# A change to a kernel

A Trainium2 kernel in raw Bass. Each change is traced through the code before it is run; then its result is given, and at the end why.

## The inputs

From the reference program:

~~~python
kernel_name = 'mk_macaron_d1_jaxref_r8_17dc33'
~~~

The reference program's inputs, by name, type and shape:

~~~text
L0_attn_x: float32 [8, 512, 128]
L0_attn_W_attn: float32 [384, 128]
L0_attn_W_proj: float32 [128, 128]
L0_attn_lora_attn_A: float32 [128, 64]
L0_attn_lora_attn_B: float32 [64, 384]
L0_attn_lora_proj_A: float32 [128, 64]
L0_attn_lora_proj_B: float32 [64, 128]
L0_attn_bn_gamma: float32 [384]
L0_attn_bn_beta: float32 [384]
L0_ffn_gate_w: float32 [32, 128]
L0_ffn_gate_up_w: float32 [32, 128, 128]
L0_ffn_down_w: float32 [32, 128, 64]
~~~

## The kernel

This version passes the check below. Parts that the changes do not touch are left out, as marked.

~~~python
from contextlib import ExitStack
import numpy as np
import concourse.bass as bass
from concourse import mybir
F32 = mybir.dt.float32
F32R = mybir.dt.float32r
ALU = mybir.AluOpType
ACT = mybir.ActivationFunctionType
AX_X = mybir.AxisListType.X
P = 128
TILES = 4
CHUNK = TILES * P
CHUNKS = 8
EXPERTS = 32
# ... lines 15 to 18 left out
MASKED = -1e30
# ... lines 20 to 28 left out
        self.ahead, self.main = ahead, main
def after(eng, sem, value):
    if not isinstance(value, int) or value > 0:
        eng.wait_ge(sem, value)
def hold(eng, sem, value):
    if isinstance(value, int):
        after(eng, sem, value)
    else:
        eng.wait_ge(sem, value)
        eng.nop(nofuse=True)
def rows(x_sb, c):
    return x_sb[:, TILES * c:TILES * c + TILES, :] if isinstance(c, int) else x_sb[:, bass.ds(TILES * c, TILES), :]
def setup_phase(ctx, nc, d, w, x_sb, bank, qkv):
    def sem(name):
        return ctx.enter_context(nc.semaphore(name))
# ... lines 44 to 66 left out
    const_step = sem("const_step")
# ... lines 68 to 70 left out
    steps = {"gate": -1, "gu0": -1, "gu1": 0, "dn0": 1, "gu2": 2, "lora": 3, "gu3": 4, "dn1": 5, "gu4": 6,
# ... lines 72 to 75 left out
    def sync(sp):
# ... lines 77 to 83 left out
        sp.dma_start(x_sb[:, 0:TILES, :], d["x"][0].rearrange("(n p) h -> p n h", p=P)).then_inc(x_in[0], 16)
        gu(0)
        gu(1)
        sp.dma_start(x_sb[:, TILES:2 * TILES, :], d["x"][1].rearrange("(n p) h -> p n h", p=P)).then_inc(x_in[1], 16)
# ... lines 88 to 99 left out
    def loads(act):
        act.dma_start(gate_nat, d["gate"]).then_inc(gate_in, 16)
        for dst, src in ((attn_nat, d["W_attn"].rearrange("(m p) c -> p m c", p=P)), (proj_nat, d["W_proj"]),
# ... lines 103 to 105 left out
            act.dma_start(dst, src).then_inc(small_in, 16)
# ... lines 107 to 111 left out
    def scalar(act, name):
        act.wait_ge(turned, number[name])
        if name[:2] == "gu":
            for t, hi, lo in halves(int(name[2])):
                i = act.activation(hi, t, ACT.Copy)
        elif name[:2] == "dn":
            q = int(name[2])
            i = act.activation(w["d_hi"][:, 4 * q:4 * q + 4, :].rearrange("p a b -> p (a b)"), b, ACT.Copy)
        elif name == "gate":
            i = act.activation(w["r_hi"][:], b[:, 0:EXPERTS], ACT.Copy)
        elif name == "lora":
            act.activation(la_at, b[0:EDIM, 0:P], ACT.Copy)
            i = act.activation(lp_at, b[0:EDIM, P:2 * P], ACT.Copy)
        elif name == "attn":
            act.activation(w["gamma_beta"][:], b[:, 3 * P:3 * P + 6], ACT.Copy)
            i = act.activation(w["qkv_t"][:], b[:, 0:3 * P], ACT.Copy)
        elif name == "delta":
            i = act.activation(delta, b[:, 0:3 * P], ACT.Copy)
        elif name == "projm":
            i = act.activation(projm_t, b[:, 0:P], ACT.Copy)
        elif name == "comb":
            i = act.activation(w["out_t"][:], b[:, 0:P], ACT.Copy)
        i.then_inc(copied, 1)
    def vector(dve, name):
        dve.wait_ge(copied, number[name])
        if name[:2] == "gu":
            for t, hi, lo in halves(int(name[2])):
                i = dve.tensor_tensor(lo, t, hi.bitcast(F32), ALU.subtract)
        elif name[:2] == "dn":
            q = int(name[2])
            s = slice(4 * q, 4 * q + 4)
            i = dve.tensor_tensor(w["d_lo"][:, s, :].rearrange("p a b -> p (a b)"), b,
                                  w["d_hi"][:, s, :].bitcast(F32).rearrange("p a b -> p (a b)"), ALU.subtract)
        elif name == "gate":
            i = dve.tensor_tensor(w["r_lo"][:], b[:, 0:EXPERTS], w["r_hi"][:].bitcast(F32), ALU.subtract)
        elif name == "delta":
            qkv_t = w["qkv_t"][:].rearrange("c (r j) -> c r j", j=3)
            i = dve.tensor_tensor(qkv_t, delta.rearrange("c (j r) -> c r j", j=3), qkv_t, ALU.add)
        else:
            i = dve.memset(w["nothing"][:], 0.0)
        i.then_inc(passed, 1)
    def gpsimd(pool):
        pool.memset(w["ident"][:], 0.0).then_inc(const_step, 1)
        pool.wait_ge(const_step, 1)
        pool.affine_select(out=w["ident"][:], in_=w["ident"][:], compare_op=ALU.not_equal, fill=1.0, base=0,
# ... lines 157 to 167 stand in the diff
        ident = w["ident"]
        if name == "gate":
            pe.wait_ge(const_step, 2)
            pe.wait_ge(gate_in, 16)
        after(pe, passed, number[name] - 1)
        if name[:2] == "gu":
            q = int(name[2])
            pe.wait_ge(gu_in[q], 16)
            for j in range(4):
                i = pe.transpose(b[:, j * P:j * P + P], gu_nat[:, 4 * q + j, :], ident[:])
        elif name[:2] == "dn":
            q = int(name[2])
            pe.wait_ge(dn_in[q], 16)
            for e in range(4):
                n = 4 * q + e
                i = pe.transpose(b[:, e * P:e * P + P], dn_nat[:, n * P:n * P + P], ident[:])
        elif name == "gate":
            i = pe.transpose(b[:, 0:EXPERTS], gate_nat, ident[0:EXPERTS, 0:EXPERTS])
        elif name == "lora":
            pe.wait_ge(small_in, 16 * 8)
            pe.transpose(b[0:EDIM, 0:P], la_a, ident[:])
            i = pe.transpose(b[0:EDIM, P:2 * P], lp_a, ident[:])
        elif name == "attn":
            for m in range(3):
                pe.transpose(b[:, m * P:m * P + P], attn_nat[:, m, :], ident[:])
            i = pe.transpose(b[:, 3 * P:3 * P + 6], bn_nat, ident[0:6, 0:6])
        elif name == "delta":
            for j in range(3):
                i = pe.matmul(b[:, j * P:j * P + P], la_b[:, j * P:j * P + P], la_at, start=True, stop=True)
        elif name == "projm":
            pe.matmul(b[:, 0:P], proj_nat, ident[:], start=True, stop=False)
            i = pe.matmul(b[:, 0:P], lp_b, lp_at, start=False, stop=True)
        elif name == "comb":
            i = pe.matmul(b[:, 0:P], proj_nat, projm_t, start=True, stop=True)
        i.then_inc(turned, 1)
    setup = Phase(tensor, scalar, vector, gpsimd, sync)
    setup.steps, setup.loads, setup.x_in, setup.const_step = steps, loads, x_in, const_step
    return setup
def ffn_buffers(ctx, nc):
    def sb(name, shape, dt=F32):
        return ctx.enter_context(nc.sbuf_tensor(name, shape, dt))
# ... lines 209 to 214 stand in the diff
    return dict(
        ln_f=ln_set("lnf"), ln_q=ln_set("lnq"),
        x_t=sb("x_t", [P, 2, 2, CHUNK], F32R),
        comb_t=sb("comb_t", [EXPERTS, CHUNK]),
        share=sb("share", [P, 2, GROUP, CHUNK]),
        scaled=sb("scaled", [P, 2, CHUNK]), hid=sb("hid", [P, 2, CHUNK]),
# ... lines 221 to 231 stand in the diff
    hid_hi, hid_lo, y_sb, top, wsum, winv = buf["hid_hi"], buf["hid_lo"], buf["y_sb"], buf["top"], buf["wsum"], buf["winv"]
    logits, rest, z, chosen, th = buf["logits"], buf["rest"], buf["z"], buf["chosen"], buf["th"]
    den, den_inv, num, wt, wn = buf["den"], buf["den_inv"], buf["num"], buf["wt"], buf["wn"]
    if qkv:
        x2_t, v_t = qkv["x2_t"], qkv["v_t"]
# ... lines 237 to 247 left out
    y_made = sem("y_made")
    misc_ready = sem("misc_ready")
    misc_read = sem("misc_read")
# ... lines 251 to 263 left out
    proj_stats_made = sem("proj_stats_made")
    stored = sem("stored")
    GATE_BANK, UP_BANK, Y_BANK, MISC_BANK = 0, 2, 4, 7
# ... lines 267 to 275 stand in the diff
        if not isinstance(c, int):
            return True
        return c >= 1 if step[2] == PREV else c <= CHUNKS - 2
    def before(c):
        if isinstance(c, int) and c < 1:
            return 0 if c < 0 else N_NEXT
        if isinstance(c, int) and c == CHUNKS:
            return before(c - 1) + N_PREV
        return 2 * N_NEXT + (c - 1) * (N_NEXT + N_PREV)
    def count(name, c):
        return before(c) + ([s[0] for s in STEPS if there(s, c)].index(name) + 1)
    def on_chunks(eng, slot):
        for p in range(PAIRS):
            slot(0, 0, p)
        with eng.Fori(0, (CHUNKS - 2) // UNROLL) as k:
# ... lines 291 to 293 left out
        for p in range(PAIRS):
            slot(CHUNKS - 1, (CHUNKS - 1) % 2, p)
    def steps_at(c, p, late):
# ... lines 297 to 305 stand in the diff
        return isinstance(c, int) and c == 0
    def tensor(pe):
        ident = w["ident"]
        def three(dst, hi, lo, x_hi, x_lo, start, stop):
            pe.matmul(dst, hi, x_hi, start=start, stop=False)
            pe.matmul(dst, hi, x_lo, start=False, stop=False)
            return pe.matmul(dst, lo, x_hi, start=False, stop=stop)
        def down(c, p):
            g = PAIRS * c + p
            if p == 0:
                after(pe, y_made, c)
            after(pe, hi_made, g + 1)
            after(pe, lo_made, g + 1)
            b = p % HSPLIT
            three(y_bank, w["d_hi"][:, p, :], w["d_lo"][:, p, :], hid_hi[:, b, :], hid_lo[:, b, :],
# ... lines 321 to 328 stand in the diff
                    last = pe.transpose(misc[:, i * P:i * P + P], y_sb[:, i * P:i * P + P], ident[:])
            elif name in ("turn_x", "turn_n"):
                ln, k = (ln_f, c + 2) if name == "turn_x" else (ln_q, c)
                after(pe, ln["xn_made"], k)
                for i in range(TILES):
                    last = pe.transpose(misc[:, i * P:i * P + P], ln["xn"][:, i, :], ident[:])
            elif name == "route":
                for i in range(TILES):
                    s = slice(i * P, i * P + P)
                    o = misc[:, i * EXPERTS:(i + 1) * EXPERTS]
                    pe.matmul(o, x_t[:, nxt, 0, s], w["r_hi"][:], start=True, stop=False)
                    pe.matmul(o, x_t[:, nxt, 1, s], w["r_hi"][:], start=False, stop=False)
# ... lines 341 to 347 stand in the diff
                    last = pe.transpose(misc[0:EXPERTS, i * P:i * P + P], wn[:, i, :], ident[:])
            elif name == "turn_v":
                for i in range(TILES):
                    last = pe.transpose(misc[:, i * P:i * P + P], v_t[:, i * P:i * P + P], ident[:])
            last.then_inc(misc_ready, 1)
        def slot(c, par, p):
# ... lines 354 to 356 left out
            if p == 0:
                after(pe, misc_read, before(c))
            after(pe, scaled_made, g - 1)
            three(bank[:, UP_BANK + b, :], w["u_hi"][:, p, :], w["u_lo"][:, p, :],
                  x_hi, x_lo, True, True).then_inc(up_ready, 1)
            after(pe, hid_made, g - 1)
            three(bank[:, GATE_BANK + b, :], w["g_hi"][:, p, :], w["g_lo"][:, p, :],
# ... lines 364 to 372 left out
        def ahead(*names):
            for name in names:
                if name in SETUP:
                    setup.tensor(pe, name)
                else:
                    step(name, -1, 1)
# ... lines 379 to 384 left out
        return Parts(ahead, main)
    def scalar(act):
        def copy_y(c):
            after(act, down_done, PAIRS * c)
            if isinstance(c, int) and c == CHUNKS:
                act.wait_ge(misc_ready, count("add", c - 1))
            act.activation(y_sb[:], y_bank, ACT.Copy).then_inc(y_made, 1)
        def read(name, c, par):
            n = count(name, c)
            nxt = 1 - par
            if name == "turn_x":
                after(act, misc_ready, n)
                act.activation(x_t[:, nxt, 0, :], misc, ACT.Copy).then_inc(misc_half, 1)
            elif name == "turn_w":
                after(act, misc_ready, n)
                after(act, comb_stored, 16 * (c + 1))
                act.activation(comb_t[:], misc[0:EXPERTS, :], ACT.Copy).then_inc(misc_read, 1)
            elif name == "turn_n":
                after(act, misc_ready, n)
# ... lines 404 to 414 stand in the diff
                               ACT.Copy).then_inc(misc_read, 1)
        def split_hi(g, p):
# ... lines 417 to 422 stand in the diff
        def slot(c, par, p):
            g = PAIRS * c + p
            for name in setup_at(c, p - 1):
                setup.scalar(act, name)
            for name in steps_at(c, p, 1):
# ... lines 428 to 435 stand in the diff
            if not (is_first(c) and p == 0):
                split_hi(g - 1, (p - 1) % PAIRS)
        def ahead(*names):
# ... lines 439 to 444 stand in the diff
                    read(name, -1, 1)
        def main():
# ... lines 447 to 452 stand in the diff
    def vector(dve):
        def ln_stats(ln, chunk, k, also=None):
            if also is not None:
                hold(dve, misc_read, also)
            elif setup and isinstance(chunk, int) and chunk < 2:
                dve.wait_ge(setup.x_in[chunk], 16)
            x = rows(x_sb, chunk)
            for i in range(TILES):
                last = dve.bn_stats(ln["stats"][:, i, :], x[:, i, :])
            last.then_inc(ln["stats_made"], 1)
            hold(dve, ln["stats_made"], k + 1)
# ... lines 464 to 476 stand in the diff
                for i in range(TILES):
                    last = dve.match_replace(rest[:, i, :], top[:, i, :], logits[:, i, :], MASKED)
                last.then_inc(rest_made, 1)
# ... lines 480 to 482 left out
            after(dve, misc_ready, count("route", c))
            dve.tensor_copy(logits[:].rearrange("p a b -> p (a b)"),
                            misc[:, 0:TILES * EXPERTS]).then_inc(misc_read, 1)
            hold(dve, misc_read, count("route", c))
            for i in range(TILES):
                last = dve.max(top[:, i, :], logits[:, i, :])
            last.then_inc(top_made, 1)
            after(dve, top_made, k + 1)
            dve.tensor_tensor(z[:], logits[:], top[:, :, 0:1].to_broadcast([P, TILES, EXPERTS]),
                              ALU.subtract).then_inc(z_made, 1)
        def weigh(c, part):
            k = c + 1
            if part == 0:
                after(dve, th_made, k + 1)
                dve.tensor_scalar(den[:], th[:], -1.0, 1.0, ALU.mult, ALU.add).then_inc(den_made, 1)
                after(dve, chosen_made, k + 1)
                dve.scalar_tensor_tensor(out=num[:], in0=th[:], scalar=1.0, in1=chosen[:],
# ... lines 500 to 512 stand in the diff
                dve.scalar_tensor_tensor(out=wn[:], in0=wt[:], scalar=0.5,
                                         in1=winv[:].to_broadcast([P, TILES, EXPERTS]),
                                         op0=ALU.mult, op1=ALU.mult).then_inc(wn_made, 1)
        def read(name, c, par):
            n = count(name, c)
            nxt = 1 - par
            if name == "add":
                x = rows(x_sb, c - 1)
                after(dve, misc_ready, n)
                dve.tensor_tensor(x, misc.rearrange("p (a b) -> p a b", a=TILES), x,
                                  ALU.add).then_inc(misc_read, 1)
            elif name == "turn_x":
                after(dve, misc_half, c + 2)
                dve.tensor_tensor(x_t[:, nxt, 1, :], misc, x_t[:, nxt, 0, :].bitcast(F32),
                                  ALU.subtract).then_inc(misc_read, 1)
            elif name == "route":
                pick(c, 0)
            elif name in ("q", "k", "v"):
                m = "qkv".index(name)
# ... lines 532 to 538 stand in the diff
            for name in setup_at(c, p - 1):
                setup.vector(dve, name)
            for name in steps_at(c, p, 1):
                read(name, c, par)
            follows = not isinstance(c, int) or c < CHUNKS - 1
            if follows and p == 0:
# ... lines 545 to 561 stand in the diff
            after(dve, up_ready, g + 1)
            after(dve, hid_made, g - 1)
            dve.tensor_tensor(scaled[:, b, :], bank[:, UP_BANK + b, :],
                              share[:, p // GROUP % 2, p % GROUP, :], ALU.mult).then_inc(scaled_made, 1)
            after(dve, scaled_made, g + 1)
            after(dve, silu_made, g + 1)
            after(dve, lo_made, g - 1)
            dve.tensor_tensor(hid[:, b, :], bank[:, GATE_BANK + b, :], scaled[:, b, :],
                              ALU.mult).then_inc(hid_made, 1)
# ... lines 571 to 581 stand in the diff
                    pick(-1, 1)
                elif name in SETUP:
                    setup.vector(dve, name)
                else:
                    read(name, -1, 1)
        def main():
            on_chunks(dve, slot)
# ... lines 589 to 595 stand in the diff
    def gpsimd(pool):
        def rstd(ln, k):
            after(pool, ln["mv_made"], k + 1)
# ... lines 599 to 610 stand in the diff
                               hid_hi[:, p % HSPLIT, :].bitcast(F32), ALU.subtract).then_inc(lo_made, 1)
        def ahead():
            rstd(ln_f, 0)
        def main():
            on_chunks(pool, slot)
            if qkv:
                rstd(ln_q, CHUNKS - 1)
        return Parts(ahead, main)
    def sync(sp):
        def send_comb(k, par):
            hold(sp, misc_read, count("turn_w", k - 1))
            sp.dma_start(comb_d[par], comb_t[:]).then_inc(comb_stored, 16)
        def spread(c, par, q):
            if q == 0:
                hold(sp, comb_stored, 16 * (c + 1))
            hold(sp, scaled_made, PAIRS * c + GROUP * (q - 1))
# ... lines 627 to 630 left out
        def store(c):
            hold(sp, misc_read, count("add", c))
            dst = out[c - 1] if isinstance(c, int) else out[bass.ds(c - 1, 1)].rearrange("a t h -> (a t) h")
            sp.dma_start(dst.rearrange("(n p) h -> p n h", p=P), rows(x_sb, c - 1)).then_inc(stored, 16)
        def chunk(c, par):
# ... lines 636 to 657 left out
    phase.misc_read, phase.steps, phase.proj_stats_made = misc_read, before(CHUNKS) + N_PREV, proj_stats_made
    return phase
def attention_phase(ctx, nc, w, x_sb, bank, buf, qkv, before_it):
    def sb(name, shape, dt=F32):
        return ctx.enter_context(nc.sbuf_tensor(name, shape, dt))
    def sem(name):
        return ctx.enter_context(nc.semaphore(name))
# ... lines 665 to 673 left out
    out_v = sb("out_v", [P, P])
    shift_row = sb("shift_row", [P, P])
    q_n, k_n, y_sb = qkv["x2_t"], qkv["v_t"], buf["y_sb"]
# ... lines 677 to 686 left out
    shift_made = sem("shift_made")
# ... lines 688 to 697 left out
    y_ready = sem("y_ready")
    y_made = sem("y_made")
# ... lines 700 to 715 stand in the diff
        return not isinstance(b, int) or b + 1 < CHUNKS
    def has_last(b):
# ... lines 718 to 726 stand in the diff
        def turn(b, j):
            if j == 0:
                after(pe, exp_made, TILES * b + TILES)
            after(pe, (even_made, odd_made)[j % 2], 2 * b + j // 2)
            for i in range(j, TILES):
                last = pe.transpose(bank[:, T_BANK + j % 2, i * P:i * P + P], probs[:, i, j * P:j * P + P],
                                    w["ident"][:])
            last.then_inc(t_ready, 1)
        def scores(b, i):
# ... lines 736 to 740 left out
            if i:
                pe.matmul(bank[:, i, 0:i * P], q_n[:, i * P:n], k_n[:, 0:i * P], start=True, stop=True)
            pe.matmul(bank[:, i, i * P:n], q_n[:, i * P:n], k_n[:, i * P:n], start=True, stop=False)
            pe.matmul(bank[:, i, i * P:n], w["ident_b"][:], w["causal_b"][:], start=False,
                      stop=True).then_inc(s_ready, 1)
        def part(b):
            if runs(b):
                turn(b, 0)
# ... lines 749 to 757 stand in the diff
                scores(b + 1, 0)
                scores(b + 1, 1)
            if runs(b):
                turn(b, 2)
                turn(b, 3)
# ... lines 763 to 780 stand in the diff
        def exps(b, i):
            after(act, low_made, TILES * b + i + 1)
# ... lines 783 to 785 left out
            act.activation(probs[:, i, 0:n], bank[:, i, 0:n], ACT.Exp, scale=-1.0, bias=low[:, i:i + 1],
                           accum_out=psum_row[:, i:i + 1]).then_inc(exp_made, 1)
        def odd(b, j):
            after(act, t_ready, TILES * b + j + 1)
            after(act, y_ready, b)
            act.activation(probs_t[:, j, j * P:CHUNK], bank[:, T_BANK + 1, j * P:CHUNK],
                           ACT.Copy).then_inc(odd_made, 1)
        def part(b):
            if scored(b):
                hold(act, s_ready, TILES * (b + 1))
                act.activation(q_n[:], flat(qkv["q"], b + 1), ACT.Identity, scale=q_scale[:],
                               bias=q_shift[:]).then_inc(q_made, 1)
            if runs(b):
                odd(b, 1)
            if scored(b):
                exps(b + 1, 0)
                exps(b + 1, 1)
            if runs(b):
                odd(b, 3)
            if scored(b):
                exps(b + 1, 2)
                exps(b + 1, 3)
            if runs(b):
# ... lines 809 to 817 stand in the diff
        last.then_inc(bn_step, 1)
        dve.wait_ge(bn_rstd_made, 1)
        col = lambda t: t[:].rearrange("p (a b) -> p a b", b=1)
        dve.tensor_tensor(col(bn_scale), w["gamma_beta"][:, 0:3].rearrange("p (a b) -> p a b", b=1), bn_rstd[:], ALU.mult).then_inc(bn_step, 1)
        dve.wait_ge(bn_step, 2)
        dve.tensor_tensor(col(bn_mean), bn_mv[:, :, 0:1], col(bn_scale), ALU.mult).then_inc(bn_step, 1)
        dve.wait_ge(bn_step, 3)
        dve.tensor_tensor(bn_shift[:], w["gamma_beta"][:, 3:6], bn_mean[:], ALU.subtract).then_inc(bn_step, 1)
        dve.wait_ge(bn_step, 4)
        dve.tensor_scalar(q_scale[:], bn_scale[:, 0:1], -SCALE, None, ALU.mult).then_inc(bn_step, 1)
        dve.tensor_scalar(q_shift[:], bn_shift[:, 0:1], -SCALE, None, ALU.mult).then_inc(bn_step, 1)
        dve.tensor_scalar(out_v[:], w["out_t"][:], bn_scale[:, 2:3], None, ALU.mult).then_inc(bn_step, 1)
# ... lines 830 to 832 left out
        def even(b, j):
            after(dve, t_ready, TILES * b + j + 1)
            after(dve, y_ready, b)
            dve.tensor_copy(probs_t[:, j, j * P:CHUNK], bank[:, T_BANK, j * P:CHUNK]).then_inc(even_made, 1)
        def lows(b, i):
            after(dve, s_ready, TILES * b + i + 1)
            after(dve, exp_made, TILES * (b - 1) + i + 1)
            dve.tensor_reduce(low[:, i:i + 1], bank[:, i, 0:i * P + P], AX_X, ALU.min).then_inc(low_made, 1)
        def part(b):
            if scored(b):
                after(dve, s_ready, TILES * (b + 1))
                dve.tensor_scalar(k_n[:], flat(qkv["k"], b + 1), bn_scale[:, 1:2], bn_shift[:, 1:2],
                                  ALU.mult, ALU.add).then_inc(k_made, 1)
            if runs(b):
                even(b, 0)
            if has_last(b):
                dve.wait_ge(shift_added, 1)
                hold(dve, o_ready, b)
# ... lines 851 to 857 stand in the diff
            if runs(b):
                after(dve, exp_made, TILES * b + TILES)
                after(dve, x_done, b)
                dve.reciprocal(inv_row[:], psum_row[:]).then_inc(inv_made, 1)
            if scored(b):
                lows(b + 1, 0)
                lows(b + 1, 1)
            if runs(b):
                even(b, 2)
            if scored(b):
# ... lines 868 to 876 stand in the diff
        pool.tensor_tensor(bn_rstd[:], bn_ve[:], w["neg_half"][:, 0:3, :], ALU.pow).then_inc(bn_rstd_made, 1)
        def copy_v(b):
            hold(pool, y_ready, b)
            pool.tensor_copy(v_n[:], rows(qkv["v"], b)).then_inc(v_made, 1)
        pool.wait_ge(before_it.misc_read, before_it.steps)
        copy_v(0)
# ... lines 883 to 889 stand in the diff
    return phase
def build(nc, x, W_attn, W_proj, lora_attn_A, lora_attn_B, lora_proj_A, lora_proj_B, gamma, beta, gate, gate_up,
          down, out):
    d = {"x": x, "W_attn": W_attn, "W_proj": W_proj, "lora_attn_A": lora_attn_A, "lora_attn_B": lora_attn_B,
         "lora_proj_A": lora_proj_A, "lora_proj_B": lora_proj_B, "gamma": gamma, "beta": beta, "gate": gate,
         "gate_up": gate_up, "down": down}
    with ExitStack() as ctx:
        def sb(name, shape, dt=F32):
            return ctx.enter_context(nc.sbuf_tensor(name, shape, dt))
        bank = ctx.enter_context(nc.psum_tensor("bank", [P, 8, CHUNK], F32))
        x_sb = sb("x_sb", [P, CHUNKS * TILES, P])
        w = {n: sb(n, [P, PAIRS, P], F32R) for n in ("g_hi", "g_lo", "u_hi", "u_lo", "d_hi", "d_lo")}
        w |= {n: sb(n, [P, EXPERTS], F32R) for n in ("r_hi", "r_lo")}
        w |= {"qkv_t": sb("qkv_t", [P, 3 * P]), "nothing": sb("nothing", [P, 1]), "out_t": sb("out_t", [P, P]), "ident": sb("ident", [P, P]),
# ... lines 904 to 910 stand in the diff
        buf = ffn_buffers(ctx, nc)
# ... lines 912 to 919 stand in the diff
            ffn_a.sync(sp).main()
            ffn_c.sync(sp).main()
        @block.gpsimd
        def _(pool):
            setup.gpsimd(pool)
# ... lines 925 to 965 stand in the diff
        "L0_ffn_gate_w", "L0_ffn_gate_up_w", "L0_ffn_down_w"]
def kernel(**inputs):
# ... lines 968 to 980 left out
~~~

## The check

Each version is built for the chip and then run in the instruction-level simulator with its race detector on. The run must end, and the outputs must be finite and agree with the reference within bounds. A version can fail by a data race, a semaphore race, a deadlock, NaN or inf, wrong values, a read of memory that it has not written, or a refusal by the build. The simulator fills memory that was never written with NaN and refuses most reads of bytes that still belong to an earlier tile. The race detector takes semaphore waits and drains, with what follows from them, as order. Queue order serves between TensorE's matmuls and transposes, except in the row-tile case below; on another engine it does not order a compute instruction's write after an earlier compute instruction's read, whatever the distance. It also counts as data races, when nothing orders them, two engines on one PSUM bank and 32-partition quadrant, reads included; two matmuls from different row tiles of one tiling mode into one bank and quadrant; and two Pool instructions in which different Q7 cores both read or both write the same 16 partitions, the cores being counted from each operand's start partition. A wait on an engine's compute instruction covers its earlier compute instructions. Most reads of SBUF or PSUM bytes last written under another tensor's name are refused, padding included.

## Change 1, to the kernel above

~~~diff
--- before.py
+++ after.py
@@ -157,11 +157,12 @@
                            pattern=[[-1, P]], channel_multiplier=1).then_inc(const_step, 1)
         pool.memset(w["neg_half"][:], -0.5).then_inc(const_step, 1)
         pool.memset(w["eps"][:], EPS).then_inc(const_step, 1)
+        pool.memset(w["zero"][:], 0.0).then_inc(const_step, 1)
         pool.memset(causal, 0.0).then_inc(const_step, 1)
-        pool.wait_ge(const_step, 5)
+        pool.wait_ge(const_step, 6)
         pool.affine_select(out=causal, in_=causal, compare_op=ALU.is_ge, fill=-MASKED, base=0,
                            pattern=[[-1, P]], channel_multiplier=1).then_inc(const_step, 1)
-        pool.wait_ge(const_step, 6)
+        pool.wait_ge(const_step, 7)
         pool.tensor_copy(w["causal_b"][:], causal).then_inc(const_step, 1)
         pool.tensor_copy(w["ident_b"][:], w["ident"][:]).then_inc(const_step, 1)
     def tensor(pe, name):
@@ -209,6 +210,7 @@
     def ln_set(name):
         return {"stats": sb(f"{name}_stats", [P, TILES, 6]), "mv": sb(f"{name}_mv", [P, TILES, 2]),
                 "ve": sb(f"{name}_ve", [P, TILES, 1]), "rstd": sb(f"{name}_rstd", [P, TILES, 1]),
+                "shift": sb(f"{name}_shift", [P, TILES, 1]),
                 "xn": sb(f"{name}_xn", [P, TILES, P])}
     small = {n: sb(n, [P, TILES, EXPERTS]) for n in
              ("logits", "rest", "z", "chosen", "th", "den", "den_inv", "num", "wt", "wn")}
@@ -221,11 +223,12 @@
         hid_hi=sb("hid_hi", [P, HSPLIT, CHUNK], F32R), hid_lo=sb("hid_lo", [P, HSPLIT, CHUNK], F32R),
         y_sb=sb("y_sb", [P, CHUNK]), top=sb("top", [P, TILES, TOPK]),
         wsum=sb("wsum", [P, TILES, 1]), winv=sb("winv", [P, TILES, 1]), **small)
-def ffn_phase(ctx, nc, tag, w, x_sb, bank, buf, qkv=None, setup=None, out=None):
+def ffn_phase(ctx, nc, tag, w, x_sb, bank, buf, qkv=None, setup=None, final=None, out=None):
     def sem(name):
         return ctx.enter_context(nc.semaphore(f"{name}_{tag}"))
     def ln_sems(name):
-        return {n: sem(f"{name}_{n}") for n in ("stats_made", "mv_made", "ve_made", "rstd_made", "xn_made")}
+        return {n: sem(f"{name}_{n}") for n in ("stats_made", "mv_made", "ve_made", "rstd_made",
+                                                "prod_made", "shift_made", "xn_made")}
     ln_f = buf["ln_f"] | ln_sems("lnf")
     ln_q = buf["ln_q"] | ln_sems("lnq") if qkv else None
     x_t, comb_t, share, scaled, hid = buf["x_t"], buf["comb_t"], buf["share"], buf["scaled"], buf["hid"]
@@ -267,9 +270,10 @@
     y_bank = bank[:, Y_BANK, :]
     misc = bank[:, MISC_BANK, :]
     NEXT, PREV = 1, -1
-    STEPS = [("turn_x", 3, NEXT), ("route", 4, NEXT), ("add", 5, PREV), ("turn_w", 9, NEXT)]
-    STEPS += [("turn_n", 10, PREV), ("q", 11, PREV), ("k", 12, PREV), ("v", 13, PREV),
+    STEPS = [("turn_x", 3, NEXT), ("route", 4, NEXT), ("add", 5, PREV), ("turn_w", 10, NEXT)]
+    STEPS += [("turn_n", 11, PREV), ("q", 12, PREV), ("k", 12, PREV), ("v", 13, PREV),
               ("turn_v", 14, PREV)] if qkv else []
+    PROJ_BANK = {"q": MISC_BANK, "k": 6, "v": 5}
     N_NEXT = sum(s[2] == NEXT for s in STEPS)
     N_PREV = len(STEPS) - N_NEXT
     def there(step, c):
@@ -297,9 +301,6 @@
         return [s[0] for s in STEPS if s[1] == p - late and there(s, c)]
     SETUP = setup.steps if setup else {}
     last_steps = [s[0] for s in STEPS if s[2] == PREV]
-    OWN = {"q": GATE_BANK, "k": GATE_BANK + 1, "v": UP_BANK}
-    def proj_bank(name, c):
-        return bank[:, OWN[name], :] if isinstance(c, int) and c == CHUNKS else misc
     def setup_at(c, p):
         return [n for n, at in SETUP.items() if at == p >= 0] if is_first(c) else []
     def is_first(c):
@@ -321,8 +322,7 @@
                   p == 0, p == PAIRS - 1).then_inc(down_done, 1)
         def step(name, c, par):
             nxt = 1 - par
-            own = isinstance(c, int) and c == CHUNKS and name in OWN
-            after(pe, misc_read, count("turn_n", c) if own else count(name, c) - 1)
+            after(pe, misc_read, count("turn_n", c) if name in ("k", "v") else count(name, c) - 1)
             if name == "add":
                 after(pe, y_made, c)
                 for i in range(TILES):
@@ -341,7 +341,8 @@
                     last = pe.matmul(o, x_t[:, nxt, 0, s], w["r_lo"][:], start=False, stop=True)
             elif name in "qkv":
                 m = "qkv".index(name)
-                last = pe.matmul(bank[:, OWN[name], :] if own else misc, w["qkv_t"][:, m * P:m * P + P], x2_t[:], start=True, stop=True)
+                last = pe.matmul(bank[:, PROJ_BANK[name], :], w["qkv_t"][:, m * P:m * P + P], x2_t[:],
+                                 start=True, stop=True)
             elif name == "turn_w":
                 after(pe, wn_made, c + 2)
                 for i in range(TILES):
@@ -404,11 +405,11 @@
                 act.activation(x2_t[:], misc, ACT.Copy).then_inc(misc_read, 1)
             elif name in ("q", "k"):
                 hold(act, proj_stats_made, 3 * (c - 1) + "qkv".index(name) + 1)
-                act.activation(rows(qkv[name], c - 1).rearrange("p a b -> p (a b)"), proj_bank(name, c),
+                act.activation(rows(qkv[name], c - 1).rearrange("p a b -> p (a b)"), bank[:, PROJ_BANK[name], :],
                                ACT.Copy).then_inc(misc_read, 1)
             elif name == "v":
                 after(act, proj_stats_made, 3 * (c - 1) + 3)
-                act.activation(v_t[:], proj_bank(name, c), ACT.Copy).then_inc(misc_read, 1)
+                act.activation(v_t[:], bank[:, PROJ_BANK[name], :], ACT.Copy).then_inc(misc_read, 1)
             elif name == "turn_v":
                 hold(act, misc_ready, n)
                 act.activation(rows(qkv["v"], c - 1).rearrange("p a b -> p (a b)"), misc,
@@ -417,6 +418,13 @@
             after(act, hid_made, g + 1)
             after(act, down_done, g + 1 - HSPLIT)
             act.activation(hid_hi[:, p % HSPLIT, :], hid[:, p % 2, :], ACT.Copy).then_inc(hi_made, 1)
+        def ln_apply(ln, chunk, k):
+            hold(act, ln["shift_made"], k + 1)
+            x = rows(x_sb, chunk)
+            for i in range(TILES):
+                last = act.activation(ln["xn"][:, i, :], x[:, i, :], ACT.Identity, scale=ln["rstd"][:, i, :],
+                                      bias=ln["shift"][:, i, :])
+            last.then_inc(ln["xn_made"], 1)
         def tanh_z(k):
             after(act, z_made, k + 1)
             act.activation(th[:], z[:], ACT.Tanh, scale=0.5).then_inc(th_made, 1)
@@ -428,8 +436,13 @@
                 read(name, c, par)
             if p == LAG and not is_first(c):
                 copy_y(c)
-            if p == 6 and (not isinstance(c, int) or c < CHUNKS - 1):
+            follows = not isinstance(c, int) or c < CHUNKS - 1
+            if follows and p == 2:
+                ln_apply(ln_f, c + 1, c + 1)
+            if follows and p == 6:
                 tanh_z(c + 1)
+            if qkv and not is_first(c) and p == 10:
+                ln_apply(ln_q, c - 1, c - 1)
             after(act, gate_ready, g + 1)
             gate_bank = bank[:, GATE_BANK + p % 2, :]
             act.activation(gate_bank, gate_bank, ACT.Silu).then_inc(silu_made, 1)
@@ -439,6 +452,8 @@
             for name in names:
                 if name == "tanh":
                     tanh_z(0)
+                elif name == "apply":
+                    ln_apply(ln_f, 0, 0)
                 elif name in SETUP:
                     setup.scalar(act, name)
                 else:
@@ -447,6 +462,8 @@
             on_chunks(act, slot)
             split_hi(PAIRS * CHUNKS - 1, PAIRS - 1)
             copy_y(CHUNKS)
+            if qkv:
+                ln_apply(ln_q, CHUNKS - 1, CHUNKS - 1)
             for name in last_steps:
                 read(name, CHUNKS, CHUNKS % 2)
         return Parts(ahead, main)
@@ -464,13 +481,6 @@
             for i in range(TILES):
                 last = dve.bn_aggr(ln["mv"][:, i, :], ln["stats"][:, i, :])
             last.then_inc(ln["mv_made"], 1)
-        def ln_apply(ln, chunk, k):
-            hold(dve, ln["rstd_made"], k + 1)
-            x = rows(x_sb, chunk)
-            for i in range(TILES):
-                last = dve.tensor_scalar(ln["xn"][:, i, :], x[:, i, :], ln["mv"][:, i, 0:1],
-                                         ln["rstd"][:, i, :], ALU.subtract, ALU.mult)
-            last.then_inc(ln["xn_made"], 1)
         def pick(c, part):
             k = c + 1
             if part == 1:
@@ -500,13 +510,12 @@
                                          op0=ALU.add, op1=ALU.mult).then_inc(num_made, 1)
                 after(dve, den_made, k + 1)
                 dve.reciprocal(den_inv[:], den[:]).then_inc(den_inv_made, 1)
-            elif part == 1:
+            else:
                 after(dve, num_made, k + 1)
                 after(dve, den_inv_made, k + 1)
                 dve.tensor_tensor(wt[:], num[:], den_inv[:], ALU.mult).then_inc(wt_made, 1)
                 after(dve, wt_made, k + 1)
                 dve.tensor_reduce(wsum[:], wt[:], AX_X, ALU.add).then_inc(wsum_made, 1)
-            else:
                 after(dve, wsum_made, k + 1)
                 dve.reciprocal(winv[:], wsum[:]).then_inc(winv_made, 1)
                 after(dve, winv_made, k + 1)
@@ -532,7 +541,7 @@
                 hold(dve, misc_ready, n)
                 at = c - 1 + CHUNKS * m
                 dst = w["proj_stats"][:, at, :] if isinstance(at, int) else w["proj_stats"][:, bass.ds(at, 1), :]
-                dve.bn_stats(dst, proj_bank(name, c)).then_inc(proj_stats_made, 1)
+                dve.bn_stats(dst, bank[:, PROJ_BANK[name], :]).then_inc(proj_stats_made, 1)
         def slot(c, par, p):
             g = PAIRS * c + p
             b = p % 2
@@ -545,17 +554,13 @@
                 ln_stats(ln_f, c + 1, c + 1)
             if setup and is_first(c) and p == PAIRS - 1:
                 dve.wait_ge(setup.x_in[2], 16)
-            if follows and p == 2:
-                ln_apply(ln_f, c + 1, c + 1)
             if follows and p == 6:
                 pick(c, 1)
-            if follows and p in (7, 8, 9):
-                weigh(c, p - 7)
+            if follows and p in (8, 9):
+                weigh(c, p - 8)
             if qkv and not is_first(c):
-                if p == 6:
+                if p == 7:
                     ln_stats(ln_q, c - 1, c - 1, count("add", c))
-                if p == 8:
-                    ln_apply(ln_q, c - 1, c - 1)
             if p % GROUP == 0:
                 q = p // GROUP
                 after(dve, share_in[q % 2], 32 * (2 * c + q // 2 + 1))
@@ -571,11 +576,11 @@
         def ahead(*names):
             for name in names:
                 if name == "stats":
+                    if final is not None:
+                        dve.wait_ge(final, 1)
                     ln_stats(ln_f, 0, 0)
-                elif name == "apply":
-                    ln_apply(ln_f, 0, 0)
                 elif name == "weigh":
-                    for part in range(3):
+                    for part in range(2):
                         weigh(-1, part)
                 elif name == "route":
                     pick(-1, 0)
@@ -589,7 +594,6 @@
             read("add", CHUNKS, 0)
             if qkv:
                 ln_stats(ln_q, CHUNKS - 1, CHUNKS - 1, count("add", CHUNKS))
-                ln_apply(ln_q, CHUNKS - 1, CHUNKS - 1)
                 for name in ("q", "k", "v"):
                     read(name, CHUNKS, 0)
         return Parts(ahead, main)
@@ -599,12 +603,16 @@
             pool.tensor_tensor(ln["ve"][:], ln["mv"][:, :, 1:2], w["eps"][:], ALU.add).then_inc(ln["ve_made"], 1)
             after(pool, ln["ve_made"], k + 1)
             pool.tensor_tensor(ln["rstd"][:], ln["ve"][:], w["neg_half"][:], ALU.pow).then_inc(ln["rstd_made"], 1)
+            after(pool, ln["rstd_made"], k + 1)
+            pool.tensor_tensor(ln["ve"][:], ln["mv"][:, :, 0:1], ln["rstd"][:], ALU.mult).then_inc(ln["prod_made"], 1)
+            after(pool, ln["prod_made"], k + 1)
+            pool.tensor_tensor(ln["shift"][:], w["zero"][:], ln["ve"][:], ALU.subtract).then_inc(ln["shift_made"], 1)
         def slot(c, par, p):
             g = PAIRS * c + p
             follows = not isinstance(c, int) or c < CHUNKS - 1
             if follows and p == 0:
                 rstd(ln_f, c + 1)
-            if qkv and not is_first(c) and p == 6:
+            if qkv and not is_first(c) and p == 7:
                 rstd(ln_q, c - 1)
             after(pool, hi_made, g + 1)
             pool.tensor_tensor(hid_lo[:, p % HSPLIT, :], hid[:, p % 2, :],
@@ -700,16 +708,21 @@
     o_ready = sem("o_ready")
     inv_made = sem("inv_made")
     x_done = sem("x_done")
-    T_BANK, Y_BANK, O_BANK = 4, 6, 7
-    y_bank = bank[:, Y_BANK, :]
-    o_bank = bank[:, O_BANK, :]
+    T_BANK, Y_BANK = 4, 6
+    y_bank = o_bank = bank[:, Y_BANK, :]
     SCALE = float(P) ** -0.5
-    def on_rows(eng, part):
+    def on_rows(eng, part, ahead):
         for b in (-1, 0, 1):
             part(b)
-        with eng.Fori(2, CHUNKS - 1) as b:
+        ahead("row 0 final")
+        with eng.Fori(2, CHUNKS - 2) as b:
             part(b)
+        ahead("part 5 done")
+        part(CHUNKS - 2)
+        ahead("part 6 done")
         part(CHUNKS - 1)
+        ahead("part 7 done")
+        part(CHUNKS)
     def runs(b):
         return not isinstance(b, int) or 0 <= b < CHUNKS
     def scored(b):
@@ -718,9 +731,7 @@
         return not isinstance(b, int) or b >= 1
     def flat(t, b):
         return rows(t, b).rearrange("p a b -> p (a b)")
-    def out_bank(b):
-        return bank[:, 0, :] if isinstance(b, int) and b == CHUNKS else o_bank
-    def tensor(pe):
+    def tensor(pe, ahead):
         pe.wait_ge(before_it.misc_read, before_it.steps)
         pe.wait_ge(bn_step, 9)
         pe.matmul(o_bank[:, 0:P], v_shift[:], w["out_t"][:], start=True, stop=True).then_inc(shift_ready, 1)
@@ -749,9 +760,8 @@
                 turn(b, 1)
             if has_last(b):
                 after(pe, y_made, b)
-                after(pe, x_done, b - 1)
                 for i in range(TILES):
-                    last = pe.matmul(out_bank(b)[:, i * P:i * P + P], y_sb[:, i * P:i * P + P], out_v[:],
+                    last = pe.matmul(o_bank[:, i * P:i * P + P], y_sb[:, i * P:i * P + P], out_v[:],
                                      start=True, stop=True)
                 last.then_inc(o_ready, 1)
             if scored(b):
@@ -763,18 +773,19 @@
             if scored(b):
                 scores(b + 1, 2)
                 scores(b + 1, 3)
+            if isinstance(b, int) and b == CHUNKS - 2:
+                ahead("in part 6")
             if runs(b):
                 after(pe, v_made, b + 1)
-                after(pe, y_made, b)
+                after(pe, x_done, b)
                 for j in range(TILES):
                     after(pe, (even_made, odd_made)[j % 2], 2 * b + j // 2 + 1)
                     last = pe.matmul(y_bank[:, j * P:CHUNK], v_n[:, j, :], probs_t[:, j, j * P:CHUNK],
                                      start=(j == 0), stop=True, skip_group_check=(j > 0))
                 last.then_inc(y_ready, 1)
         pe.wait_ge(shift_made, 1)
-        on_rows(pe, part)
-        return part
-    def scalar(act):
+        on_rows(pe, part, ahead)
+    def scalar(act, ahead):
         act.wait_ge(shift_ready, 1)
         act.activation(shift_row[:], o_bank[:, 0:P], ACT.Copy).then_inc(shift_made, 1)
         act.wait_ge(bn_step, 9)
@@ -809,9 +820,8 @@
                 after(act, y_ready, b + 1)
                 after(act, o_ready, b)
                 act.activation(y_sb[:], y_bank, ACT.Copy).then_inc(y_made, 1)
-        on_rows(act, part)
-        return part
-    def vector(dve):
+        on_rows(act, part, ahead)
+    def vector(dve, ahead):
         dve.wait_ge(before_it.proj_stats_made, 3 * CHUNKS)
         for m in range(3):
             last = dve.bn_aggr(bn_mv[:, m, :], w["proj_stats"][:, m * CHUNKS:(m + 1) * CHUNKS, :])
@@ -851,7 +861,7 @@
                 hold(dve, inv_made, b)
                 x = rows(x_sb, b - 1)
                 for i in range(TILES):
-                    last = dve.scalar_tensor_tensor(out=x[:, i, :], in0=out_bank(b)[:, i * P:i * P + P],
+                    last = dve.scalar_tensor_tensor(out=x[:, i, :], in0=o_bank[:, i * P:i * P + P],
                                                     scalar=inv_row[:, i:i + 1], in1=x[:, i, :],
                                                     op0=ALU.mult, op1=ALU.add)
                 last.then_inc(x_done, 1)
@@ -868,9 +878,8 @@
                 lows(b + 1, 2)
                 lows(b + 1, 3)
         dve.wait_ge(before_it.misc_read, before_it.steps)
-        on_rows(dve, part)
-        return part
-    def gpsimd(pool):
+        on_rows(dve, part, ahead)
+    def gpsimd(pool, ahead):
         pool.wait_ge(bn_step, 1)
         pool.tensor_tensor(bn_ve[:], bn_mv[:, :, 1:2], w["eps"][:, 0:3, :], ALU.add).then_inc(bn_ve_made, 1)
         pool.wait_ge(bn_ve_made, 1)
@@ -883,7 +892,10 @@
         pool.wait_ge(shift_made, 1)
         pool.tensor_tensor(x_sb[:], x_sb[:], shift_row[:].rearrange("p (a b) -> p a b", a=1)
                            .to_broadcast([P, TILES * CHUNKS, P]), ALU.add).then_inc(shift_added, 1)
-        with pool.Fori(1, CHUNKS) as b:
+        for b in (1, 2):
+            copy_v(b)
+        ahead()
+        with pool.Fori(3, CHUNKS) as b:
             copy_v(b)
     phase = Phase(tensor, scalar, vector, gpsimd, None)
     phase.x_done = x_done
@@ -904,7 +916,7 @@
               "ident_b": sb("ident_b", [P, P], mybir.dt.bfloat16),
               "causal_b": sb("causal_b", [P, P], mybir.dt.bfloat16),
               "gamma_beta": sb("gamma_beta", [P, 6]),
-              "eps": sb("eps", [P, TILES, 1]), "neg_half": sb("neg_half", [P, TILES, 1]),
+              "eps": sb("eps", [P, TILES, 1]), "zero": sb("zero", [P, TILES, 1]), "neg_half": sb("neg_half", [P, TILES, 1]),
               "proj_stats": sb("proj_stats", [P, 3 * CHUNKS, 6])}
         qkv = {n: sb(f"{n}_all", [P, CHUNKS * TILES, P]) for n in "qkv"}
         qkv |= {"x2_t": sb("x2_t", [P, CHUNK]), "v_t": sb("v_t", [P, CHUNK])}
@@ -912,8 +924,10 @@
         setup = setup_phase(ctx, nc, d, w, x_sb, bank, qkv)
         ffn_a = ffn_phase(ctx, nc, "a", w, x_sb, bank, buf, qkv=qkv, setup=setup)
         attn = attention_phase(ctx, nc, w, x_sb, bank, buf, qkv, ffn_a)
-        ffn_c = ffn_phase(ctx, nc, "c", w, x_sb, bank, buf, out=out)
+        ffn_c = ffn_phase(ctx, nc, "c", w, x_sb, bank, buf, final=attn.x_done, out=out)
         block = ctx.enter_context(nc.Block())
+        def between(parts, steps):
+            return lambda place: parts.ahead(*steps.get(place, ()))
         @block.sync
         def _(sp):
             setup.sync(sp)
@@ -925,41 +939,33 @@
             a, c = ffn_a.gpsimd(pool), ffn_c.gpsimd(pool)
             a.ahead()
             a.main()
-            attn.gpsimd(pool)
-            c.ahead()
+            attn.gpsimd(pool, c.ahead)
             c.main()
         @block.scalar
         def _(act):
             a, c = ffn_a.scalar(act), ffn_c.scalar(act)
             setup.loads(act)
-            a.ahead("gate", "turn_x", "gu0", "tanh", "turn_w")
+            a.ahead("apply", "gate", "turn_x", "gu0", "tanh", "turn_w")
             a.main()
-            part = attn.scalar(act)
-            c.ahead("turn_x", "tanh")
-            part(CHUNKS)
-            c.ahead("turn_w")
+            attn.scalar(act, between(c, {"row 0 final": ["apply"], "part 5 done": ["turn_x"],
+                                         "part 6 done": ["tanh"], "part 7 done": ["turn_w"]}))
             c.main()
         @block.vector
         def _(dve):
-            dve.wait_ge(setup.const_step, 4)
+            dve.wait_ge(setup.const_step, 5)
             a, c = ffn_a.vector(dve), ffn_c.vector(dve)
-            a.ahead("stats", "gate", "apply", "turn_x", "gu0", "route", "weigh")
+            a.ahead("stats", "gate", "turn_x", "gu0", "route", "weigh")
             a.main()
-            part = attn.vector(dve)
-            c.ahead("stats", "apply", "turn_x", "route")
-            part(CHUNKS)
-            c.ahead("weigh")
+            attn.vector(dve, between(c, {"row 0 final": ["stats"], "part 5 done": ["turn_x"],
+                                         "part 6 done": ["route"], "part 7 done": ["weigh"]}))
             c.main()
         @block.tensor
         def _(pe):
             a, c = ffn_a.tensor(pe), ffn_c.tensor(pe)
             a.ahead("gate", "turn_x", "gu0", "route", "turn_w")
             a.main()
-            part = attn.tensor(pe)
-            pe.wait_ge(attn.x_done, CHUNKS - 1)
-            c.ahead("turn_x", "route")
-            part(CHUNKS)
-            c.ahead("turn_w")
+            attn.tensor(pe, between(c, {"part 5 done": ["turn_x"], "in part 6": ["route"],
+                                        "part 7 done": ["turn_w"]}))
             c.main()
 _INS = ["L0_attn_x", "L0_attn_W_attn", "L0_attn_W_proj", "L0_attn_lora_attn_A", "L0_attn_lora_attn_B",
         "L0_attn_lora_proj_A", "L0_attn_lora_proj_B", "L0_attn_bn_gamma", "L0_attn_bn_beta",
~~~

### Trace

1. Hunks in order.
- Setup gpsimd: one more memset (`zero`) on `const_step`; later waits go 5→6 and 6→7.
- `ln_set`: new `shift` [P,4,1]; new semaphores `prod_made`, `shift_made`.
- STEPS: turn_w 9→10, turn_n 11, q and k 12, v 13. `PROJ_BANK` is q 7, k 6, v 5 for every chunk; `OWN`/`proj_bank` go. PE's wait for k and v becomes `count("turn_n", c)`.
- `ln_apply` moves from DVE to ACT as Identity with scale `rstd` and bias `shift`.
- `weigh` goes from three parts to two; `ln_q` stats move to slot 7.
- Pool `rstd` gains a product and a subtraction.
- Attention: O_BANK 7 becomes bank 6, shared with y; `on_rows` takes `ahead` hooks; Pool peels rows 1 and 2.
- Build: `zero` buffer, `final=attn.x_done`, new ahead lists, DVE's `const_step` wait 4→5.

2. `const_step`. Increments: ident 1, select 2, neg_half 3, eps 4, zero 5, causal 6. `wait_ge(const_step, 6)` covers the causal memset before the select; that makes 7, and the copy waits 7. Pool's `rstd` reads `zero` after that wait, on the engine that wrote it. DVE's 5 matches zero. A `const_step` wait in left-out lines cannot be judged.

3. Operands of the new ACT apply: `ln["rstd"][:, i, :]` and `ln["shift"][:, i, :]` are [P,1] fp32 in SBUF. The Trainium skill's ScalarE page gives an ACTIVATE scale and bias as per-partition pointer operands. The value is x·rstd + (0 − mean·rstd), the same normalisation. Pool's three new inputs and outputs are SBUF, [P,4,1], all from partition 0. The growth is tiny.

4. Pool chain for k. `ve` is added, waited, read by pow, then overwritten by the product after `after(pool, ln["rstd_made"], k + 1)`; the subtraction waits `prod_made`. Can the next `ve` write overtake the subtraction's read of k? It waits `mv_made` k+2. DVE reaches that bn_aggr after its turn_x read, `after(dve, misc_half, c + 2)`. That came from ACT after `misc_ready`, PE after `xn_made`, ACT after `shift_made`. So subtraction k is finished, and so is ACT's reading of `rstd` and `shift`.

5. DVE lost its `rstd_made` wait. Does it still know that Pool has read `mv`, before bn_aggr k+1? For ln_f the same chain through misc_half serves: chunk 1's turn_x is read in slot 0, stats for chunk 2 start at c=1, p=0. For ln_q, stats at slot 7 of chunk c+1 follow `hold(dve, misc_ready, n)` for q of chunk c, which lies behind turn_n, `xn_made` and `shift_made`. The old `stats` reads are covered too.

6. xn overwritten by ACT. ACT's ln_f apply for c+1 at p=2 follows its own `after(act, misc_ready, n)` for the previous turn_x; that is completion of the PE transposes. For ln_q, ACT's turn_n read waits misc_ready likewise. x_sb reaches ACT through shift, mv and stats, with stats held on `x_in` or on add's misc_read. DVE's adds to that chunk come much later, behind turn_x.

7. Slot order. In chunk c: DVE reads add at 6, ln_q stats at 7, Pool at 7, ACT apply at 10, PE turn_n at 11, reads at 12. weigh runs at 8 and 9, PE turn_w at 10, ACT's read at 11. No engine waits on a later slot of itself. At the tail ACT does copy_y(8), ln_apply for k=7 waiting shift 8, with Pool's tail `rstd(ln_q, CHUNKS - 1)` feeding it after DVE's add and stats. No cycle.

8. q, k and v in flight together. PE's k and v wait only for turn_n's misc_read, so x2_t is written. Are banks 6 and 5 free? Main uses 0–3, 4 and 7. The previous chunk's k and v were read before turn_n c, whose count is larger. Each bank is read by DVE, then by ACT after `proj_stats_made` 3(c−1)+1, +2, +3, so the two readers never share it at once. misc_read for q, k, v and turn_v all comes from ACT in order; turn_v waits for v's count, so bank 7 is past q. misc_ready keeps PE's order q, k, v. The setup banks are in left-out lines, but setup runs only ahead of chunk 0 and in chunk 0.

9. Sharing bank 6 by y and o. The shift matmul follows `misc_read` steps, so k's reads are over; `shift_made` precedes the rows. Row 0: y waits x_done 0, no wait. ACT copies it, y_made 1. Part 1: o waits y_made 1, o_ready 1, DVE finals, x_done 1, then y waits `after(pe, x_done, b)` = 1. Middle b=4: o after y_made 4, y after x_done 4. The removed x_done b−1 wait before o is implied by y of part b−1. Part 8: o after y_made 8, DVE reads bank 6, nothing in phase c writes bank 6 since `qkv` is None. Does y wait on something behind itself? DVE's final in part b needs o_ready b and inv_made b, neither of which comes from y of b. That closes without a cycle.

10. Row 0 ahead. After part(1) on DVE, `final` ≥ 1 is met by DVE's own x_done 1. Pool, in copy_v(2), needs y_ready 2 from part 1, then waits mv_made; DVE's part 1 needs no copy_v(2). PE's y(2) needs v_made 3, which copies 0 to 2 supply before the hook. Pool then resumes at 3 and ends at 7: the same eight copies. x row 0 already includes the shift, since DVE waited `shift_added`.

11. Later hooks. PE turn_x after part 5 uses bank 7, now free in attention, and waits xn_made 1. ACT and DVE read it after their part 5. PE's route inside part 6 needs misc_read 1, given by DVE before its part 6. DVE picks after part 6; ACT's tanh after its part 6 needs z_made. ACT's part 6 ends on y_ready 7, which PE gives after route; route does not need tanh. DVE weighs after part 7, PE turn_w follows wn_made, ACT copies it. PE's part(8) comes after turn_w, and DVE's part 8 after weigh. All directions run forward.

12. Start of phase a: ACT's apply now precedes gate. It needs DVE stats, first in DVE's list, and Pool's rstd after setup. PE gate needs only const_step and the DMA. No cycle.

13. One open matter: attention's buffers at lines 665–673 and 677–686 are left out, so whether probs or v_n borrows bytes that phase c's earlier ahead steps write cannot be read; the printed ones, x2_t, v_t and y_sb, are not touched by apply, turn_x, route or weigh.

14. No fault stands. The riskiest new access is y written over o in bank 6, closed by `after(pe, x_done, b)`; next is reuse of `ve`, closed through mv_made. The forecast is a pass, with the unseen buffer definitions as the remaining risk.

Verdict before the run: it passes the check (chance of passing: 80 in 100).

### Result

The version passed the check.

## Why change 1 passed

A near version deadlocked:

~~~text
DeadlockException: Deadlock detected!
simulate(): machine quiescent with 9 timeline(s) still parked — deadlock:
  Core 0: ACT waits for PL, PL waits for PE, PE waits for ACT.
  The program has branches, so an instruction said to be still to come may never run.
  Core 0: ACT is stuck at I-1716 (Activation, kernel.py:425): lnf_shift_made_c (Sem189) is 0 and must be >= 1. PL I-660 (TensorTensor, kernel.py:609) would add 1, but comes 8 instructions after I-641, where PL is stuck; 3 more instructions would add to it.
[cut]
~~~

From that version to this one:

~~~diff
--- before.py
+++ after.py
@@ -880,5 +880,5 @@
         dve.wait_ge(before_it.misc_read, before_it.steps)
         on_rows(dve, part, ahead)
-    def gpsimd(pool):
+    def gpsimd(pool, ahead):
         pool.wait_ge(bn_step, 1)
         pool.tensor_tensor(bn_ve[:], bn_mv[:, :, 1:2], w["eps"][:, 0:3, :], ALU.add).then_inc(bn_ve_made, 1)
@@ -893,5 +893,8 @@
         pool.tensor_tensor(x_sb[:], x_sb[:], shift_row[:].rearrange("p (a b) -> p a b", a=1)
                            .to_broadcast([P, TILES * CHUNKS, P]), ALU.add).then_inc(shift_added, 1)
-        with pool.Fori(1, CHUNKS) as b:
+        for b in (1, 2):
+            copy_v(b)
+        ahead()
+        with pool.Fori(3, CHUNKS) as b:
             copy_v(b)
     phase = Phase(tensor, scalar, vector, gpsimd, None)
@@ -937,6 +940,5 @@
             a.ahead()
             a.main()
-            attn.gpsimd(pool)
-            c.ahead()
+            attn.gpsimd(pool, c.ahead)
             c.main()
         @block.scalar
~~~

The place most easily broken is Pool's queue order in attention. ACT now applies phase c's normalisation at "row 0 final", before its parts 2 onward, and `ln_apply` waits `hold(act, ln["shift_made"], k + 1)`, which Pool's `rstd(ln_f, 0)` is the first to raise. What keeps it right is `for b in (1, 2):` followed by `ahead()`, ahead of `with pool.Fori(3, CHUNKS) as b:`. `copy_v(2)` needs `y_ready` 2, which PE gives in part 1, and part 1 stands before the ACT hook. So Pool reaches `rstd` without anything that ACT still owes.

The near version queued the whole of `Fori(1, CHUNKS)` before `c.ahead()`. Its message shows the cycle: ACT stuck on `lnf_shift_made_c` at 0, needing 1; Pool parked at I-641, eight instructions before I-660, which would raise it; PE waiting for ACT. Likely Pool's stuck wait is `hold(pool, y_ready, b)` at b = 3: PE's y of part 2 waits on `odd_made` for transposed probabilities that ACT copies in its part 2, after its hook. The message does not name that wait.

The rule comes from the code and the message: an engine's queue issues in order, so an increment queued behind a wait on the waiting engine's later work never comes.

On a chip. No chip run of this version is shown, and a pass in the simulator leaves that open.

The trace in hindsight. Step 10 decided it: "PE's y(2) needs v_made 3, which copies 0 to 2 supply before the hook", and Pool "needs y_ready 2 from part 1". Recounted: parts 0 and 1 give `y_ready` 1 and 2, and `copy_v(0)` to `copy_v(2)` give `v_made` 3; both hold. It did not spell out that a later hook would close a cycle through ACT.

Step 5's "slot 0" is a slip: by `("turn_x", 3, NEXT)` and `steps_at(c, p, 1)` DVE reads chunk 1's turn_x at slot 4 of chunk 0, and the order it argues still holds. Step 8 left the setup banks, and step 13 attention's buffers, to left-out lines; step 2 likewise left other `const_step` waits open. The pass settles these for the simulated run, as it does the sharing of bank 6 in step 9.

To carry over. When work that one engine waits for is queued on another engine among a loop's waits, check that every wait ahead of it there can be met by what the waiting engine has already issued.
